# A change to a kernel

A Trainium2 kernel in raw Bass. Each change is traced through the code before it is run; then its result is given, and at the end why.

## The inputs

From the reference program:

~~~python
kernel_name = 'mk_perceiver_d2_seqx_r8_6b68b2'
~~~

The reference program's inputs, by name, type and shape:

~~~text
x: float32 [32, 64, 128]
ctx_768: float32 [32, 128, 96]
mask_BxS2_bf1: bool [32, 128]
L0_xattn_Wq: float32 [128, 1024]
L0_xattn_Wk: float32 [96, 1024]
L0_xattn_Wv: float32 [96, 1024]
L0_xattn_Wo: float32 [1024, 128]
L0_xattn_bo: float32 [128]
L0_attn_A_log: float32 [128, 16]
L0_attn_Dp: float32 [128]
L0_attn_W_xproj: float32 [128, 160]
L0_attn_b_xproj: float32 [160]
L0_attn_W_out: float32 [128, 128]
L0_attn_b_out: float32 [128]
L0_ffn_Wr: float32 [8, 128]
L0_ffn_A: float32 [8, 64, 128]
L0_ffn_Bw: float32 [8, 128, 64]
L1_xattn_Wq: float32 [128, 128]
L1_xattn_Wk: float32 [96, 128]
L1_xattn_Wv: float32 [96, 128]
L1_xattn_Wo: float32 [128, 128]
L1_attn_W: float32 [128, 384]
L1_ffn_q_node_w: float32 [15, 128]
L1_ffn_q_node_b: float32 [15]
L1_ffn_q_w1: float32 [16, 128, 64]
L1_ffn_q_b1: float32 [16, 64]
L1_ffn_q_w2: float32 [16, 64, 128]
L1_ffn_q_b2: float32 [16, 128]
L1_ffn_k_node_w: float32 [15, 128]
L1_ffn_k_node_b: float32 [15]
L1_ffn_k_w1: float32 [16, 128, 64]
L1_ffn_k_b1: float32 [16, 64]
L1_ffn_k_w2: float32 [16, 64, 128]
L1_ffn_k_b2: float32 [16, 128]
L1_ffn_v_node_w: float32 [15, 128]
L1_ffn_v_node_b: float32 [15]
L1_ffn_v_w1: float32 [16, 128, 64]
L1_ffn_v_b1: float32 [16, 64]
L1_ffn_v_w2: float32 [16, 64, 128]
L1_ffn_v_b2: float32 [16, 128]
~~~

## The kernel

This version passes the check below. Parts that the changes do not touch are left out, as marked.

~~~python
from contextlib import ExitStack
import numpy as np
import concourse.bass as bass
from concourse import mybir
F32 = mybir.dt.float32
BF16 = mybir.dt.bfloat16
U8 = mybir.dt.uint8
ALU = mybir.AluOpType
ACT = mybir.ActivationFunctionType
AX = mybir.AxisListType
P = 128
EPS = 1e-5
BIG = 1e30
MASK_NEG = -9000000000000000.0
STOP = 99
def wait(eng, sem, value):
    if isinstance(value, int) and value <= 0:
        return
    eng.wait_ge(sem, value)
def build(nc, A, out):
    B, S, D = 32, 64, 128
    KEYS, CD = 128, 96
    H = 16
    T = B * S // P
    CH = 4
    CT = T // CH
    CW = CT * P
    NS = 16
    E, R = 8, 64
    LV, LW = 16, 64
    NB = LV * LW // P
    NN = 15
    XA_SCALE = (64 ** -0.5, 8 ** -0.5)
    D_SCALE = float(D) ** -0.5
    with ExitStack() as ctx:
        def sb(name, shape, dt=F32):
            return ctx.enter_context(nc.sbuf_tensor(name, shape, dt))
        def sem(name):
            return ctx.enter_context(nc.semaphore(name))
        bank = [ctx.enter_context(nc.psum_tensor(f"bank{n}", [P, 1024], F32)) for n in range(4)]
        def ps(n):
            return bank[n // 2][:, 512 * (n % 2):512 * (n % 2) + 512]
        x = sb("x_sb", [P, T, D])
        xnT = sb("xnT", [P, T * P])
        ident = sb("ident", [P, P])
        ones = sb("ones", [1, P])
        st6 = sb("st6", [P, T, 6])
        mean = sb("mean", [P, T])
        lnv = sb("lnv", [P, 3, T])
        rstd = sb("rstd", [P, T])
        std = sb("std", [P, T])
        xn = sb("xn", [P, 2, CT, D])
        epsc = sb("epsc", [P, 1])
        onec = sb("onec", [P, 1])
        rows = sb("rows", [1, 3 * P])
        ctxT = sb("ctxT", [CD, B * KEYS])
        cx = sb("cx", [P, 4, CD])
        M = sb("M", [P, H, CD])
        N = sb("N", [CD, H, P])
        hmask = sb("hmask", [P, H])
        pool = sb("pool", [P, 17920])
        def at(o, shape, parts=P, dt=F32):
            n = int(np.prod(shape))
            words = n * (2 if dt is BF16 else 4) // 4
            v = pool[0:parts, o:o + words]
            if dt is not F32:
                v = v.bitcast(dt)
            if len(shape) == 2:
                v = v.rearrange("p (a b) -> p a b", b=shape[1])
            elif len(shape) == 3:
                v = v.rearrange("p (a b c) -> p a b c", b=shape[1], c=shape[2])
            return v
        qmT = [at(2048 * n, (2, H, S)) for n in range(2)]
        OT = [at(4096 + 2048 * n, (H, P), CD) for n in range(2)]
        prob = [at(8192 + 1024 * n, (8, KEYS)) for n in range(2)]
        PT = [at(10240 + 1024 * n, (8, P)) for n in range(2)]
# ... lines 77 to 129 left out
        wqkv = at(0, (384,))
# ... lines 131 to 141 left out
        w1 = sb("w1", [P, 3, LV * LW])
# ... lines 143 to 146 left out
        nb = sb("nb", [1, 3 * NN])
        hT = [at(7168 + 4096 * n, (NB, CW)) for n in range(2)]
        dec = at(15360, (T, 3, NN))
        selt = sb("selt", [P, T, 3, 32])
        lvl = at(16128, (T * 3, 8))
        selT = sb("selT", [96, T * P])
        seln = at(16512, (T * P,), 96, BF16)
        lselb = sb("lselb", [96, NB, P], BF16)
        s_phase = sem("phase_done")
        ld = {n: sem("ld_" + n) for n in ("x", "w0", "ctx", "msk", "w1", "scan", "moe", "l1x", "wqkv", "tree")}
        cx_in = [sem(f"cx_in{n}") for n in range(4)]
        s_out = sem("out_written")
        names = {}
        def S_(name):
            if name not in names:
                names[name] = sem(name)
            return names[name]
        phases = [0] * 5
        def end_phase(eng, k):
            phases[k] += 1
            eng.drain().then_inc(s_phase, 1)
            eng.wait_ge(s_phase, 5 * phases[k])
        def pt_bank(layer, hh):
            return ps(6 if layer and hh else 4)
        block = ctx.enter_context(nc.Block())
        @block.sync
        def _(sp):
            sp.dma_start(x[:], A["x"]).then_inc(ld["x"], 16)
            for t, n in ((wqT, "l0_wqT"), (wkT, "l0_wkT"), (wvT, "l0_wvT"), (wo, "l0_wo"), (rows[:, 0:P], "l0_bo")):
                sp.dma_start(t, A[n]).then_inc(ld["w0"], 16)
            sp.dma_start(ctxT[0:CD, :], A["ctxT"]).then_inc(ld["ctx"], 16)
            for t, n in ((wx[:], "wx"), (wout[:], "wout"), (bx[:], "bx_d"), (bbc[:], "bx_bc"), (alog[:], "alog"),
                         (dp[:], "dp"), (rows[:, P:2 * P], "bout")):
                sp.dma_start(t, A[n]).then_inc(ld["scan"], 16)
            sp.dma_start(wrT[:], A["wrT"]).then_inc(ld["moe"], 16)
            for t, n in ((wq1, "l1_wq"), (wk1, "l1_wk"), (wv1, "l1_wv"), (wo1, "l1_wo")):
                sp.dma_start(t[:], A[n]).then_inc(ld["l1x"], 16)
            for n, name in enumerate("qkv"):
                sp.dma_start(w1[:, n, :], A[name + "_w1"]).then_inc(ld["tree"], 16)
                sp.dma_start(w2[:, n], A[name + "_w2"]).then_inc(ld["tree"], 16)
                sp.dma_start(b1[:, n], A[name + "_b1"]).then_inc(ld["tree"], 16)
                sp.dma_start(b2[32 * n:32 * n + LV, :], A[name + "_b2"]).then_inc(ld["tree"], 16)
                sp.dma_start(nw[:, NN * n:NN * n + NN], A[name + "_nw"]).then_inc(ld["tree"], 16)
                sp.dma_start(nb[:, NN * n:NN * n + NN], A[name + "_nb"]).then_inc(ld["tree"], 16)
            def contexts(layer):
                uses, first = ((2, 4), (1, 0))[layer]
                def load(b, n):
                    if layer == 0:
                        src = A["ctx"][:, bass.ds(b, 1), :].rearrange("p a c -> p (a c)")
                        sp.dma_start(cx[:, n, :], src).then_inc(cx_in[n], 16)
                    else:
                        sp.dma_start(cxT[:, n, :], A["ctxT"][:, bass.ds(b * KEYS, KEYS)]).then_inc(cx_in[n], 16)
                for n in range(4):
                    load(n, n)
                with sp.Fori(0, B // 4 - 1) as i:
                    for n in range(4):
                        sp.wait_ge(S_("xa_o0" if layer == 0 else "xa_v1"), uses * (4 * i + n + 1) + first)
                        load(4 * i + 4 + n, n)
            end_phase(sp, 0)
            contexts(0)
            def stop():
                sp.wait_ge(ld["scan"], 112); sp.wait_ge(ld["tree"], 288); sp.wait_ge(ld["l1x"], 64); sp.wait_ge(ld["moe"], 16)
                sp.dma_start(out, x[:]).then_inc(s_out, 16)
                sp.wait_ge(s_out, 16)
            for k in range(2):
                end_phase(sp, 0)
                if STOP == k: return stop()
            sp.dma_start(aT, A["aT"]).then_inc(ld["moe"], 16)
            sp.dma_start(bw, A["bw"]).then_inc(ld["moe"], 16)
            end_phase(sp, 0)
            if STOP == 2: return stop()
            sp.dma_start(msk8, A["mask"]).then_inc(ld["msk"], 16)
            contexts(1)
            end_phase(sp, 0)
            if STOP == 3: return stop()
            sp.dma_start(wqkv, A["wqkv"]).then_inc(ld["wqkv"], 16)
            end_phase(sp, 0)
            if STOP == 4: return stop()
            end_phase(sp, 0)
            end_phase(sp, 0)
            sp.dma_start(out, x[:]).then_inc(s_out, 16)
            sp.wait_ge(s_out, 16)
        @block.gpsimd
        def _(g):
            g.memset(ident[:], 0.0).then_inc(S_("g0"), 1)
            g.memset(hmask[:], 1.0).then_inc(S_("g0"), 1)
            g.memset(bselb[:], 0.0).then_inc(S_("g0"), 1)
# ... lines 234 to 236 left out
            g.memset(ones[:], 1.0).then_inc(S_("g0"), 1)
            g.memset(epsc[:], EPS).then_inc(S_("g0"), 1)
            g.memset(onec[:], 1.0).then_inc(S_("g0"), 1)
            g.memset(selt[:], 0.0).then_inc(S_("g0"), 1)
# ... lines 241 to 256 left out
                            pattern=[[P, 4], [1, P]], channel_multiplier=-R).then_inc(S_("g1"), 1)
            g.wait_ge(S_("g1"), 6)
            g.affine_select(out=esel[:], in_=esel[:], compare_op=ALU.is_ge, fill=0.0, base=R - 1,
                            pattern=[[-P, 4], [-1, P]], channel_multiplier=R).then_inc(S_("g1"), 1)
            ls = lselb[:].rearrange("p k (u m) -> p k u m", u=2)
            for n in range(3):
                g.affine_select(out=ls, in_=ls, compare_op=ALU.not_equal, fill=1.0, base=-32 * n,
                                pattern=[[-2, NB], [-1, 2], [0, LW]], channel_multiplier=1).then_inc(S_("g1"), 1)
                g.wait_ge(S_("g1"), 8 + n)
            def normalise(layer):
                recip, done = S_(f"xa_recip{layer}"), S_(f"xa_prob{layer}")
                g.sem_inc(done, 2)
                with g.Fori(0, T) as t:
                    for u in range(2):
                        g.wait_ge(recip, 2 * t + u + 1)
                        g.tensor_tensor(prob[u], prob[u], rs[:, u, :, None].broadcast_to([P, 8, KEYS]),
                                        ALU.mult).then_inc(done, 1)
            end_phase(g, 1)
            normalise(0)
            end_phase(g, 1)
            if STOP == 0: return
            for n in range(NS):
                g.wait_ge(S_("sc_abar0"), n + 1)
                g.memset(abar[n % 2][:, 0:2048:S], 0.0).then_inc(S_("sc_abar"), 1)
            end_phase(g, 1)
            if STOP == 1: return
            end_phase(g, 1)
            if STOP == 2: return
            normalise(1)
            end_phase(g, 1)
            if STOP == 3: return
            g.memset(pd, 0.0).then_inc(S_("pd_zero"), 1)
            g.memset(keep, 1.0).then_inc(S_("g3"), 1)
            g.wait_ge(S_("g3"), 1)
            for u in range(2):
                ku = keep[64 * u:64 * u + 64, :]
                g.affine_select(out=ku, in_=ku, compare_op=ALU.is_ge, fill=0.0, base=0,
                                pattern=[[1, S]], channel_multiplier=-1).then_inc(S_("keep"), 1)
            end_phase(g, 1)
            if STOP == 4: return
            end_phase(g, 1)
            if STOP == 5: return
            end_phase(g, 1)
        @block.tensor
        def _(pe):
            def norm_transposes(k):
                if k == 0:
                    pe.wait_ge(S_("consts"), 1)
                with pe.Fori(0, CH // 2) as i:
                    for u in range(2):
                        pe.wait_ge(S_("ln_ev"), CH * k + 2 * i + u + 1)
                        for m in range(CT):
                            pe.wait_ge(S_("ln_xn"), T * k + CT * (2 * i + u) + m + 1)
                            tr = pe.transpose(ps(u)[:, P * m:P * m + P], xn[:, u, m, :], ident[:])
                        tr.then_inc(S_("ln_tr"), 1)
            def turns(layer, tb, u, hh):
                if tb is None:
                    return
                b = 2 * tb + u
                if hh == 0:
                    pe.wait_ge(S_(f"xa_prob{layer}"), b + 3)
                pe.wait_ge(S_(f"xa_ptev{layer}"), 2 * b + hh + 1)
                for j in range(4):
                    mm = pe.transpose(pt_bank(layer, hh)[:, P * j:P * j + P], prob[u][:, 4 * hh + j, :], ident[:])
                mm.then_inc(S_(f"xa_pt{layer}"), 1)
            def xattn0():
                pe.wait_ge(ld["w0"], 16 * 5)
                for c in range(4):
                    for h in range(4 * c, 4 * c + 4):
# ... lines 326 to 331 left out
                    mm.then_inc(S_("xa_n"), 1)
                pe.wait_ge(ld["ctx"], 16)
                pe.wait_ge(S_("xa_w"), 8)
                pe.sem_inc(S_("xa_y0"), 2)
                pe.sem_inc(S_("xa_o0"), 4)
                q_out, sc_free = S_("xa_qev0"), S_("xa_exp0")
                def body(tq, ta, tb, f):
                    def queries(c):
                        if tq is None:
                            return
                        wait(pe, q_out, 4 * tq + c)
                        for h in range(4):
                            mm = pe.matmul(ps(6)[0:CD, P * h:P * h + P], M[:, 4 * c + h, :],
                                           xnT[:, bass.ds(tq * P, P)], start=True, stop=True)
                        mm.then_inc(S_("xa_q0"), 1)
                    def scores(u, hh):
                        if ta is None:
                            return
                        if hh == 0:
                            pe.wait_ge(q_out, 4 * ta + 4)
                            pe.wait_ge(sc_free, 2 * ta + u + 1)
                        kv = ctxT[:, bass.ds((2 * ta + u) * KEYS, KEYS)]
                        for j in range(4 * hh, 4 * hh + 4):
                            mm = pe.matmul(bank[u][:, P * j:P * j + P],
                                           qmT[f][0:CD, u, 2 * j:2 * j + 2, :].rearrange("p a b -> p (a b)"), kv,
                                           start=True, stop=True)
                        if hh == 1:
                            mm.then_inc(S_("xa_sc0"), 1)
                    def values(u, hh):
                        if tb is None:
                            return
                        b = 2 * tb + u
                        slot = 2 * (1 - f) + u
                        if hh == 0:
                            pe.wait_ge(cx_in[slot], 16 * group[0] + 16)
                        pe.wait_ge(S_("xa_ptev0"), 2 * b + hh + 2)
                        pe.wait_ge(S_("xa_oev0"), 2 * b + hh + 1)
                        pe.matmul(ps(5)[0:CD, :], cx[:, slot, :], PT[u][:, 4 * hh:4 * hh + 4, :],
                                  start=True, stop=True).then_inc(S_("xa_o0"), 1)
                    def project():
                        if tb is None:
                            return
                        pe.wait_ge(S_("xa_add0"), tb + 1)
                        pe.wait_ge(S_("xa_oev0"), 4 * tb + 4)
                        pe.matmul(ps(7)[:, 0:P], ones[:], rows[:, 0:P], start=True, stop=False)
                        for h in range(H):
                            if h == H // 2:
                                pe.wait_ge(S_("xa_oev0"), 4 * tb + 5)
                            mm = pe.matmul(ps(7)[:, 0:P], OT[1 - f][:, h, :], N[:, h, :], start=False, stop=(h == H - 1))
                        mm.then_inc(S_("xa_y0"), 1)
                    for u in range(2):
                        turns(0, tb, u, 0)
                        queries(2 * u)
                        scores(u, 0)
                        turns(0, tb, u, 1)
                        scores(u, 1)
                        values(u, 0)
                        queries(2 * u + 1)
                        values(u, 1)
                    project()
# ... lines 392 to 412 left out
                def body(tq, ta, tb, f):
                    def queries():
                        if tq is None:
                            return
                        wait(pe, S_("xa_add1"), tq - 1)
                        wait(pe, S_("xa_qev1"), tq)
                        pe.matmul(ps(7)[:, P:2 * P], wq1[:], xnT[:, bass.ds(tq * P, P)], start=True, stop=True).then_inc(S_("xa_q1"), 1)
                    def scores(u, hh):
                        if ta is None:
                            return
                        if hh == 0:
                            pe.wait_ge(S_("xa_qev1"), ta + 1)
                            pe.wait_ge(S_("xa_exp1"), 2 * ta + u + 1)
                        off = (2 * ta + u) * KEYS
                        for j in range(4 * hh, 4 * hh + 4):
                            rows_j = bank[u][:, P * j:P * j + P]
                            pe.matmul(rows_j, onesb[:], mrow[:, bass.ds(off, KEYS)], start=True, stop=False)
                            mm = pe.matmul(rows_j, qmT[f][:, u, 2 * j:2 * j + 2, :].rearrange("p a b -> p (a b)"),
                                           kTx[:, bass.ds(off, KEYS)], start=False, stop=True)
                        if hh == 1:
                            mm.then_inc(S_("xa_sc1"), 1)
                    def project_values(u):
                        if tb is None:
                            return
                        slot = 2 * (1 - f) + u
                        pe.wait_ge(cx_in[slot], 16 * (B // 4) + 16 * group[0] + 16)
                        pe.wait_ge(S_("xa_oev1"), 2 * tb + u + 1)
                        pe.matmul(ps(5)[:, 0:P], cxT[:, slot, :], wv1[:], start=True, stop=True).then_inc(S_("xa_v1"), 1)
                    def values(u):
                        if tb is None:
                            return
                        b = 2 * tb + u
                        pe.wait_ge(S_("xa_vev1"), b + 1)
                        pe.wait_ge(S_("xa_ptev1"), 2 * b + 4)
                        for g in range(4):
                            mm = pe.matmul(ps(5)[32 * g:32 * g + 32, 0:4 * S], vs[:, u, 32 * g:32 * g + 32],
                                           PT[u][:, 2 * g:2 * g + 2, :], start=True, stop=True)
                        mm.then_inc(S_("xa_o1"), 1)
                    def project():
                        if tb is None:
                            return
                        pe.wait_ge(S_("xa_add1"), tb + 1)
                        pe.wait_ge(S_("xa_oev1"), 2 * tb + 3)
                        if tq is not None:
                            pe.wait_ge(S_("xa_qev1"), tq + 1)
                        for m in range(4):
                            mm = pe.matmul(ps(7)[:, 0:P], Om[1 - f][:, m, :], wo1[:], start=(m == 0), stop=(m == 3))
                        mm.then_inc(S_("xa_y1"), 1)
                    for u in range(2):
                        turns(1, tb, u, 0)
                        turns(1, tb, u, 1)
                        if u == 0:
                            queries()
                        project_values(u)
                        scores(u, 0)
                        scores(u, 1)
                        values(u)
                    project()
# ... lines 471 to 523 left out
            norm_transposes(2)
            pe.wait_ge(S_("ln_ev"), 3 * CH + 2)
            pe.wait_ge(ld["moe"], 48)
            pe.matmul(ps(7)[0:B, 0:E], xnT[:, 0:2048:S], wrT[:], start=True, stop=True).then_inc(S_("me_lg"), 1)
            pe.wait_ge(S_("me_gate"), 1)
            pe.transpose(ps(7)[0:E, 64:64 + B], gate[:], ident[0:B, 0:B]).then_inc(S_("me_gT"), 1)
            pe.wait_ge(S_("me_gTs"), 1)
            for k in range(4):
                mm = pe.matmul(ps(7)[:, 128 + B * k:128 + B * k + B], esel[:, k, :], gT[:], start=True, stop=True)
            mm.then_inc(S_("me_gx"), 1)
            for c in range(CH):
                for k in range(4):
                    n = 4 * c + k
                    if n >= 2:
                        pe.wait_ge(S_("me_mev"), n - 1)
                    pe.matmul(ps(n % 2), aT[:, k, :], xnT[:, CW * c:CW * c + CW], start=True, stop=True).then_inc(S_("me_m"), 1)
                pe.wait_ge(S_("me_mev"), 4 * c + 4)
                for t in range(CT):
# ... lines 542 to 548 left out
            norm_transposes(3)
            pe.wait_ge(S_("ln_ev"), 4 * CH + 2)
            xattn1()
            end_phase(pe, 2)
            if STOP == 3: return
            def attend(k):
# ... lines 555 to 558 left out
                mm.then_inc(S_("at_sc"), 1)
                pe.wait_ge(S_("at_p"), 2 * k + 2)
                for c in range(CH):
                    for t in range(CT):
                        mm = pe.transpose(ps(2 + c)[:, P * t:P * t + P], pd[:, CT * c + t, :], ident[:])
                    mm.then_inc(S_("at_pt"), 1)
                for c in range(CH):
                    pe.wait_ge(S_("at_ptev"), CH * k + c + 1)
                    if c >= 2:
                        pe.wait_ge(S_("at_add"), CH * k + c - 1)
                    for t in range(CT):
                        mm = pe.matmul(ps(6 + c % 2)[:, P * t:P * t + P], pdT[:, CT * c + t, :], v[:, CT * c + t, :],
                                       start=True, stop=True)
                    mm.then_inc(S_("at_y"), 1)
            norm_transposes(4)
            pe.wait_ge(S_("ln_ev"), 5 * CH + 2)
            pe.wait_ge(ld["wqkv"], 16)
            for c in range(CH):
                for w in range(2):
# ... lines 578 to 592 left out
            norm_transposes(5)
            pe.wait_ge(S_("ln_ev"), 6 * CH + 2)
            pe.wait_ge(ld["tree"], 16 * 18)
            for t in range(T):
                o = ps(2 + t // 8)[:, 48 * (t % 8):48 * (t % 8) + 3 * NN]
# ... lines 598 to 607 left out
            def hidden(g2):
                c, w = divmod(g2, 3)
                r = slice(32 * w, 32 * w + LV)
                for k in range(NB):
                    n = NB * g2 + k
                    if n >= 4:
                        pe.wait_ge(S_("lf_h0" if n % 2 == 0 else "lf_h1"), (n - 4) // 2 + 1)
                    pe.matmul(ps(n % 4), lselb[r, k, :], seln[r, CW * c:CW * c + CW], start=True, stop=False)
                    pe.matmul(ps(n % 4), w1[:, w, P * k:P * k + P], xnT[:, CW * c:CW * c + CW], start=False,
                              stop=True).then_inc(S_("lf_pre"), 1)
# ... lines 618 to 642 left out
                    leaves_out(g2 - 1)
            pe.wait_ge(S_("lf_oev"), 12)
            end_phase(pe, 2)
            if STOP == 5: return
            attend(1)
            end_phase(pe, 2)
            if STOP == 6: return
        @block.vector
        def _(dve):
            def layernorm(k):
                if k == 0:
                    dve.wait_ge(ld["x"], 16)
                with dve.Fori(0, CH) as i:
                    for m in range(CT):
                        t = CT * i + m
                        dve.bn_stats(st6[:, bass.ds(t, 1), :].rearrange("p a b -> p (a b)"),
                                     x[:, bass.ds(t, 1), :].rearrange("p a b -> p (a b)")).then_inc(S_("ln_st"), 1)
                me, ve, mo, vo = (st6[:, :, n] for n in (1, 2, 4, 5))
                dve.wait_ge(S_("ln_st"), T * (k + 1))
                dve.tensor_tensor(lnv[:, 0], me, mo, ALU.subtract).then_inc(S_("ln_a"), 1)
                dve.tensor_tensor(lnv[:, 1], ve, vo, ALU.add).then_inc(S_("ln_a"), 1)
                dve.tensor_tensor(lnv[:, 2], me, mo, ALU.add).then_inc(S_("ln_a"), 1)
                dve.wait_ge(S_("ln_a"), 5 * k + 3)
                dve.tensor_tensor(lnv[:, 0], lnv[:, 0], lnv[:, 0], ALU.mult).then_inc(S_("ln_a"), 1)
                dve.tensor_scalar(mean[:], lnv[:, 2], 0.5, None, ALU.mult).then_inc(S_("ln_a"), 1)
                dve.wait_ge(S_("ln_a"), 5 * k + 5)
                dve.scalar_tensor_tensor(out=lnv[:, 1], in0=lnv[:, 1], scalar=4.0 / D, in1=lnv[:, 0],
                                         op0=ALU.mult, op1=ALU.add).then_inc(S_("ln_mv"), 1)
                dve.wait_ge(S_("ln_std"), k + 1)
                dve.reciprocal(rstd[:], std[:]).then_inc(S_("ln_r"), 1)
                dve.wait_ge(S_("ln_r"), k + 1)
                with dve.Fori(0, CH // 2) as i:
                    for u in range(2):
                        dve.wait_ge(S_("ln_ev"), CH * k + 2 * i + u + 1)
                        for m in range(CT):
                            t = CT * (2 * i + u) + m
                            dve.tensor_scalar(xn[:, u, m, :], x[:, bass.ds(t, 1), :].rearrange("p a b -> p (a b)"),
                                              mean[:, bass.ds(t, 1)], rstd[:, bass.ds(t, 1)],
                                              ALU.subtract, ALU.mult).then_inc(S_("ln_xn"), 1)
            def xattn(layer):
                n_q, n_o = ((4, 2), (1, 1))[layer]
                def sl(name):
                    return S_(f"xa_{name}{layer}")
                if layer == 0:
                    for c in range(4):
                        dve.wait_ge(S_("xa_m"), c + 1)
                        dve.tensor_scalar(M[:, 4 * c:4 * c + 4, :], ps(c)[:, 0:4 * CD].rearrange("p (a b) -> p a b", b=CD),
                                          XA_SCALE[0], None, ALU.mult).then_inc(S_("xa_w"), 1)
                        dve.wait_ge(S_("xa_n"), c + 1)
                        dve.tensor_copy(N[:, 4 * c:4 * c + 4, :],
                                        ps(4 + c)[0:CD, :].rearrange("p (a b) -> p a b", b=P)).then_inc(S_("xa_w"), 1)
                else:
                    dve.wait_ge(S_("consts"), 2)
                    dve.tensor_reduce(gmask[:], hmask[:].rearrange("p (g m) -> p m g", m=4), AX.X, ALU.add).then_inc(S_("gmask"), 1)
                    dve.wait_ge(S_("gmask"), 1)
                    dve.tensor_scalar(hmask[:], hmask[:], XA_SCALE[1], None, ALU.mult).then_inc(S_("gmask"), 1)
                    dve.wait_ge(ld["msk"], 16)
                    dve.tensor_scalar(mrow, msk8, -1.0, BIG, ALU.add, ALU.mult).then_inc(S_("xa_mask"), 1)
                    for c in range(0, 8):
                        dve.wait_ge(S_("xa_k"), c + 1)
                        dve.tensor_copy(kTx[:, CW * c:CW * c + CW], ps(6 + c % 2)).then_inc(S_("xa_kev"), 1)
                    dve.wait_ge(S_("gmask"), 2)
                dve.sem_inc(sl("oev"), 1)
                dve.sem_inc(sl("add"), 1)
                def body(tq, ta, tb, f):
                    def queries(c):
                        if tq is None or c >= n_q:
                            return
                        dve.wait_ge(sl("q"), n_q * tq + c + 1)
                        wait(dve, sl("sc"), 2 * tq - 2)
                        if layer == 0:
                            dve.tensor_copy(qmT[1 - f][0:CD, :, 4 * c:4 * c + 4, :].rearrange("p u h t -> p h u t"),
                                            ps(6)[0:CD, :].rearrange("p (h u t) -> p h u t", u=2, t=S)).then_inc(sl("qev"), 1)
                        else:
                            q = ps(7)[:, P:2 * P].rearrange("p (u t) -> p u t", t=S)
                            dve.tensor_tensor(qmT[1 - f], q[:, :, None, :].broadcast_to([P, 2, H, S]),
                                              hmask[:, None, :, None].broadcast_to([P, 2, H, S]), ALU.mult).then_inc(sl("qev"), 1)
                    def maxima(u):
                        if ta is None:
                            return
                        dve.wait_ge(sl("sc"), 2 * ta + u + 1)
                        dve.tensor_reduce(nmx[:, u, :], bank[u][:, :].rearrange("p (j k) -> p j k", k=KEYS), AX.X, ALU.max,
                                          negate=True).then_inc(sl("mx"), 1)
                    def reciprocals(t, u):
                        if t is None:
                            return
                        dve.wait_ge(sl("exp"), 2 * t + u + 3)
                        dve.wait_ge(sl("prob"), 2 * t + u + 1)
                        dve.reciprocal(rs[:, u, :], sm[:, u, :]).then_inc(sl("recip"), 1)
                    def outputs(u, hh):
                        if tb is None or hh >= n_o:
                            return
                        b = 2 * tb + u
                        dve.wait_ge(sl("o"), (2 * b + hh + 5) if layer == 0 else b + 3)
                        if u == 0 and hh == 0:
                            dve.wait_ge(sl("y"), tb + 1)
                        if layer == 0:
                            dve.tensor_copy(OT[1 - f][:, 8 * hh:8 * hh + 8, 64 * u:64 * u + 64],
                                            ps(5)[0:CD, :].rearrange("p (h t) -> p h t", t=S)).then_inc(sl("oev"), 1)
                        else:
                            dve.tensor_tensor(Om[1 - f][:, :, 64 * u:64 * u + 64],
                                              ps(5)[:, 0:4 * S].rearrange("p (h t) -> p h t", t=S),
                                              gmask[:, :, None].broadcast_to([P, 4, S]), ALU.mult).then_inc(sl("oev"), 1)
                    def own_values(u):
                        if tb is None or layer == 0:
                            return
                        dve.wait_ge(sl("v"), 2 * tb + u + 1)
                        dve.wait_ge(sl("o"), 2 * tb + u + 1)
                        dve.tensor_copy(vs[:, u, :], ps(5)[:, 0:P]).then_inc(sl("vev"), 1)
                    def add():
                        if tb is None:
                            return
                        dve.wait_ge(sl("y"), tb + 3)
                        xt = x[:, bass.ds(tb, 1), :].rearrange("p a b -> p (a b)")
                        dve.tensor_tensor(xt, ps(7)[:, 0:P], xt, ALU.add).then_inc(sl("add"), 1)
                    if layer == 0:
                        for u in range(2):
                            reciprocals((tb, ta)[u], 1 - u)
                            queries(2 * u)
                            maxima(u)
                            outputs(u, 0)
                            queries(2 * u + 1)
                            outputs(u, 1)
                    else:
                        own_values(0)
# ... lines 768 to 774 left out
                        outputs(1, 0)
                    add()
                body(0, None, None, 1)
                body(1, 0, None, 0)
                with dve.Fori(0, T // 2 - 1) as i:
                    body(2 * i + 2, 2 * i + 1, 2 * i, 1)
                    body(2 * i + 3, 2 * i + 2, 2 * i + 1, 0)
                body(None, T - 1, T - 2, 1)
                body(None, None, T - 1, 0)
            layernorm(0)
            end_phase(dve, 3)
            if STOP == -1: return
            xattn(0)
            end_phase(dve, 3)
            if STOP == 0: return
            layernorm(1)
            dve.wait_ge(ld["scan"], 16 * 7)
            dve.tensor_scalar(ddp[:], ident[:], dp[:, 0:1], None, ALU.mult).then_inc(S_("ddp"), 1)
            dve.wait_ge(S_("ln_ev"), 2 * CH + 2)
            for c in range(CH):
                cc = slice(CW * c, CW * c + CW)
                dve.wait_ge(S_("sc_t"), c + 1)
                dve.tensor_scalar(delta[:, cc], ps(c % 2), bx[:, 0:1], 0.0, ALU.add, ALU.max).then_inc(S_("sc_d0"), 1)
                dve.wait_ge(S_("sc_bc"), c + 1)
                if c:
                    dve.wait_ge(S_("sc_sp"), 5 * c)
                dve.tensor_scalar(bcf, ps(2 + c % 2)[0:32, :], bbc[:, 0:1], None, ALU.add).then_inc(S_("sc_bcf"), 1)
                dve.wait_ge(S_("sc_bcf"), c + 1)
                dve.tensor_copy(bcs[0:32, cc], bcf).then_inc(S_("sc_sp"), 1)
                dve.wait_ge(S_("sc_sp"), 5 * c + 1)
                dve.tensor_tensor(bcr, bcf, bcs[0:32, cc], ALU.subtract).then_inc(S_("sc_sp"), 1)
                dve.wait_ge(S_("sc_sp"), 5 * c + 2)
                dve.tensor_copy(bcs[32:64, cc], bcr).then_inc(S_("sc_sp"), 1)
                dve.wait_ge(S_("sc_sp"), 5 * c + 3)
                dve.tensor_copy(bcf, bcs[32:64, cc]).then_inc(S_("sc_sp"), 1)
                dve.wait_ge(S_("sc_sp"), 5 * c + 4)
                dve.tensor_tensor(bcf, bcr, bcf, ALU.subtract).then_inc(S_("sc_sp"), 1)
                dve.wait_ge(S_("sc_sp"), 5 * c + 5)
                dve.tensor_copy(bcs[64:96, cc], bcf).then_inc(S_("sc_split"), 1)
                dve.wait_ge(S_("sc_split"), c + 1)
            for c in range(CH):
                cc = slice(CW * c, CW * c + CW)
                dve.wait_ge(S_("sc_ln"), c + 1)
                dve.wait_ge(S_("sc_d0"), c + 1)
                dve.tensor_tensor(delta[:, cc], delta[:, cc], tmp[c], ALU.add).then_inc(S_("sc_delta"), 1)
                dve.wait_ge(S_("sc_delta"), c + 1)
                dve.tensor_tensor(du[:, cc], delta[:, cc], xnT[:, cc], ALU.mult).then_inc(S_("sc_du"), 1)
            for k in range(4 * NS + 1):
                n, c = divmod(k, 4)
                if k < 4 * NS:
                    cc = slice(CW * c, CW * c + CW)
                    dve.wait_ge(S_("sc_b"), k + 1)
                    if k == 0:
                        dve.wait_ge(S_("sc_du"), CH)
                    dve.tensor_tensor(bxs[k % 2], ps(k % 2), du[:, cc], ALU.mult).then_inc(S_("sc_bx"), 1)
                if k:
                    m = k - 1
                    dve.wait_ge(S_("sc_c"), m + 1)
                    dve.wait_ge(S_("sc_h"), m + 1)
                    if m >= 2:
                        dve.wait_ge(S_("sc_acc"), m - 1)
                    dve.tensor_tensor(hc[m % 2], ps(2 + m % 2), hs[m % 2], ALU.mult).then_inc(S_("sc_hc"), 1)
                if k < 4 * NS:
                    dve.wait_ge(S_("sc_bx"), k + 1)
                    dve.wait_ge(S_("sc_abar"), n + 1)
                    if k >= 2:
                        dve.wait_ge(S_("sc_hc"), k - 1)
                    dve.tensor_tensor_scan(hs[k % 2], abar[n % 2][:, cc], bxs[k % 2], 0.0, ALU.mult, ALU.add).then_inc(S_("sc_h"), 1)
            for c in range(CH):
                dve.wait_ge(S_("sc_out"), c + 1)
                xt = x[:, CT * c:CT * c + CT, :].rearrange("p a b -> p (a b)")
                dve.tensor_tensor(xt, ps(c), xt, ALU.add)
            end_phase(dve, 3)
            if STOP == 1: return
            layernorm(2)
            link = [0]
            def chain(ins):
                ins.then_inc(S_("chain"), 1)
                link[0] += 1
                dve.wait_ge(S_("chain"), link[0])
            dve.wait_ge(S_("me_lg"), 1)
# ... lines 856 to 871 left out
            chain(dve.reciprocal(lmx[:, 1:2], lmx[:, 1:2]))
            dve.tensor_scalar(gate[:], gate[:], lmx[:, 1:2], None, ALU.mult).then_inc(S_("me_gate"), 1)
            dve.wait_ge(S_("me_gT"), 1)
            dve.tensor_copy(gT[:], ps(7)[0:E, 64:64 + B]).then_inc(S_("me_gTs"), 1)
            dve.wait_ge(S_("me_gx"), 1)
            chain(dve.tensor_copy(gx[:], ps(7)[:, 128:128 + 4 * B].rearrange("p (k b) -> p k b", b=B)))
            for c in range(CH):
                for k in range(4):
                    n = 4 * c + k
                    dve.wait_ge(S_("me_m"), n + 1)
                    if k == 0 and c >= 2:
                        dve.wait_ge(S_("me_y"), c - 1)
                    dve.tensor_tensor(midT[c % 2][:, k, :].rearrange("p (b s) -> p b s", s=S),
                                      ps(n % 2).rearrange("p (b s) -> p b s", s=S),
                                      gx[:, k, 8 * c:8 * c + 8, None].broadcast_to([P, 8, S]), ALU.mult).then_inc(S_("me_mev"), 1)
            for c in range(CH):
                dve.wait_ge(S_("me_y"), c + 1)
                xt = x[:, CT * c:CT * c + CT, :].rearrange("p a b -> p (a b)")
                dve.tensor_tensor(xt, ps(2 + c), xt, ALU.add)
            end_phase(dve, 3)
            if STOP == 2: return
            layernorm(3)
            xattn(1)
            end_phase(dve, 3)
            if STOP == 3: return
            def attend(k):
                def chunk(c):
                    return slice(8 * c, 8 * c + 8)
# ... lines 900 to 911 left out
                chain(dve.tensor_reduce(asm[:], sc, AX.X, ALU.add))
                chain(dve.reciprocal(ars[:], asm[:]))
                dve.wait_ge(S_("pd_zero"), k + 1)
                for u in range(2):
                    r = slice(64 * u, 64 * u + 64)
                    dve.tensor_tensor(pd[r, :, 64 * u:64 * u + 64], sc[r], ars[r, :, None].broadcast_to([64, T, S]),
                                      ALU.mult).then_inc(S_("at_p"), 1)
                for c in range(CH):
                    dve.wait_ge(S_("at_y"), CH * k + c + 1)
                    xt = x[:, CT * c:CT * c + CT, :].rearrange("p a b -> p (a b)")
                    dve.tensor_tensor(xt, ps(6 + c % 2), xt, ALU.add).then_inc(S_("at_add"), 1)
            layernorm(4)
            for c in range(CH):
                dve.wait_ge(S_("sa_v"), c + 1)
                dve.tensor_copy(v[:, CT * c:CT * c + CT, :], ps(2 + c).rearrange("p (a b) -> p a b", b=D)).then_inc(S_("sa_vev"), 1)
            attend(0)
            end_phase(dve, 3)
            if STOP == 4: return
            layernorm(5)
            dve.wait_ge(S_("tr_sc"), 1)
# ... lines 932 to 948 left out
            for c in range(CH):
                dve.wait_ge(S_("tr_st"), c + 1)
                dve.tensor_copy(selT[:, CW * c:CW * c + CW], ps(4 + c)[0:96, :]).then_inc(S_("tr_selT"), 1)
                dve.tensor_scalar(seln[:, CW * c:CW * c + CW], ps(4 + c)[0:96, :], -1.0, BIG, ALU.add,
                                  ALU.mult).then_inc(S_("tr_selT"), 1)
            for g2 in range(3 * CH + 1):
                if g2 < 3 * CH:
# ... lines 956 to 962 left out
                if g2:
# ... lines 964 to 969 left out
                    else:
                        dve.tensor_copy(v[:, CT * c:CT * c + CT, :], o.rearrange("p (a b) -> p a b", b=D)).then_inc(S_("lf_oev"), 1)
            end_phase(dve, 3)
            if STOP == 5: return
            dve.memset(pd, 0.0).then_inc(S_("pd_zero"), 1)
            attend(1)
            end_phase(dve, 3)
            if STOP == 6: return
        @block.scalar
        def _(act):
            def layernorm(k):
                if k == 0:
                    act.wait_ge(S_("g0"), 11)
                    act.sem_inc(S_("ln_ev"), 2)
                act.wait_ge(S_("ln_mv"), k + 1)
                act.activation(std[:], lnv[:, 1], ACT.Sqrt, bias=epsc[:, 0:1], scale=0.25).then_inc(S_("ln_std"), 1)
                with act.Fori(0, CH // 2) as i:
                    for u in range(2):
                        c = 2 * i + u
                        act.wait_ge(S_("ln_tr"), CH * k + c + 1)
                        act.copy(xnT[:, bass.ds(c * CW, CW)], ps(u)).then_inc(S_("ln_ev"), 1)
            def xattn(layer):
                def sl(name):
                    return S_(f"xa_{name}{layer}")
                act.sem_inc(sl("ptev"), 1 + layer)
                act.sem_inc(sl("exp"), 2)
                def body(ta, tb):
                    def exponentials(u):
                        if ta is None:
                            return
                        b = 2 * ta + u
                        act.wait_ge(sl("mx"), b + 1)
                        wait(act, sl("pt"), 2 * b - 2)
                        for j in range(8):
                            ex = act.activation(prob[u][:, j, :], bank[u][:, P * j:P * j + P], ACT.Exp,
                                                bias=nmx[:, u, j:j + 1], accum_out=sm[:, u, j:j + 1])
                        ex.then_inc(sl("exp"), 1)
                    def turned(u, hh):
                        if tb is None:
                            return
                        b = 2 * tb + u
                        act.wait_ge(sl("pt"), 2 * b + hh + 1)
                        act.wait_ge(sl("o"), (2 * b + hh + 1) if layer == 0 else b + 1)
                        act.copy(PT[u][:, 4 * hh:4 * hh + 4, :],
                                 pt_bank(layer, hh).rearrange("p (j r) -> p j r", r=P)).then_inc(sl("ptev"), 1)
                    turned(0, 0)
                    turned(0, 1)
                    exponentials(0)
                    turned(1, 0)
                    turned(1, 1)
                    exponentials(1)
                body(0, None)
                with act.Fori(0, T // 2 - 1) as i:
                    body(2 * i + 1, 2 * i)
                    body(2 * i + 2, 2 * i + 1)
                body(T - 1, T - 2)
                body(None, T - 1)
# ... lines 1027 to 1066 left out
            def attend(k):
                act.wait_ge(S_("at_sub"), k + 1)
                act.activation(sc, sc, ACT.Exp).then_inc(S_("at_exp"), 1)
                for c in range(CH):
                    act.wait_ge(S_("at_pt"), CH * k + c + 1)
                    act.copy(pdT[:, CT * c:CT * c + CT, :], ps(2 + c).rearrange("p (a b) -> p a b", b=P)).then_inc(S_("at_ptev"), 1)
# ... lines 1073 to 1095 left out
def kernel(**inputs):
    import concourse.bacc as bacc
    from concourse.bass_utils import run_bass_kernel_spmd as run
    def a(name):
        return np.asarray(inputs[name])
    T, B, D = 16, 32, 128
# ... lines 1102 to 1106 left out
    def blocks(m, rows=128):
        return m.reshape(-1, rows, m.shape[-1]).transpose(1, 0, 2)
# ... lines 1109 to 1138 left out
    for name, m in w.items():
        arrays["in_" + name] = m = np.ascontiguousarray(m)
        aps[name] = nc.dram_tensor("in_" + name, m.shape, mybir.dt.from_np(m.dtype), kind="ExternalInput").ap()
    out = nc.dram_tensor("out_0", (128, T, D), F32, kind="ExternalOutput").ap()
# ... lines 1143 to 1146 left out
~~~

## The check

Each version is built for the chip and then run in the instruction-level simulator with its race detector on. The run must end, and the outputs must be finite and agree with the reference within bounds. A version can fail by a data race, a semaphore race, a deadlock, NaN or inf, wrong values, a read of memory that it has not written, or a refusal by the build. The simulator fills memory that was never written with NaN and refuses most reads of bytes that still belong to an earlier tile.

## Change 1, to the kernel above

~~~diff
--- before.py
+++ after.py
@@ -51,6 +51,7 @@
         std = sb("std", [P, T])
         xn = sb("xn", [P, 2, CT, D])
         epsc = sb("epsc", [P, 1])
+        warm = sb("warm", [P, 16])
         onec = sb("onec", [P, 1])
         rows = sb("rows", [1, 3 * P])
         ctxT = sb("ctxT", [CD, B * KEYS])
@@ -153,7 +154,7 @@
         seln = at(16512, (T * P,), 96, BF16)
         lselb = sb("lselb", [96, NB, P], BF16)
         s_phase = sem("phase_done")
-        ld = {n: sem("ld_" + n) for n in ("x", "w0", "ctx", "msk", "w1", "scan", "moe", "l1x", "wqkv", "tree")}
+        ld = {n: sem("ld_" + n) for n in ("x0", "x1", "x2", "x3", "w0", "ctx", "msk", "w1", "scan", "moe", "l1x", "wqkv", "tree")}
         cx_in = [sem(f"cx_in{n}") for n in range(4)]
         s_out = sem("out_written")
         names = {}
@@ -171,7 +172,8 @@
         block = ctx.enter_context(nc.Block())
         @block.sync
         def _(sp):
-            sp.dma_start(x[:], A["x"]).then_inc(ld["x"], 16)
+            for c in range(CH):
+                sp.dma_start(x[:, CT * c:CT * c + CT, :], A["x"][:, CT * c:CT * c + CT, :]).then_inc(ld[f"x{c}"], 16)
             for t, n in ((wqT, "l0_wqT"), (wkT, "l0_wkT"), (wvT, "l0_wvT"), (wo, "l0_wo"), (rows[:, 0:P], "l0_bo")):
                 sp.dma_start(t, A[n]).then_inc(ld["w0"], 16)
             sp.dma_start(ctxT[0:CD, :], A["ctxT"]).then_inc(ld["ctx"], 16)
@@ -263,6 +265,14 @@
                 g.affine_select(out=ls, in_=ls, compare_op=ALU.not_equal, fill=1.0, base=-32 * n,
                                 pattern=[[-2, NB], [-1, 2], [0, LW]], channel_multiplier=1).then_inc(S_("g1"), 1)
                 g.wait_ge(S_("g1"), 8 + n)
+            def layernorm(k):
+                g.wait_ge(S_("ln_r"), k + 1)
+                for c in range(CH):
+                    g.wait_ge(S_("ln_ev"), CH * k + c + 1)
+                    for m in range(CT // 2, CT):
+                        t = CT * c + m
+                        g.tensor_scalar(xn[:, c % 2, m, :], x[:, t, :], mean[:, t:t + 1], rstd[:, t:t + 1],
+                                        ALU.subtract, ALU.mult).then_inc(S_("ln_xng"), 1)
             def normalise(layer):
                 recip, done = S_(f"xa_recip{layer}"), S_(f"xa_prob{layer}")
                 g.sem_inc(done, 2)
@@ -271,20 +281,25 @@
                         g.wait_ge(recip, 2 * t + u + 1)
                         g.tensor_tensor(prob[u], prob[u], rs[:, u, :, None].broadcast_to([P, 8, KEYS]),
                                         ALU.mult).then_inc(done, 1)
+            layernorm(0)
             end_phase(g, 1)
             normalise(0)
             end_phase(g, 1)
             if STOP == 0: return
+            layernorm(1)
             for n in range(NS):
                 g.wait_ge(S_("sc_abar0"), n + 1)
                 g.memset(abar[n % 2][:, 0:2048:S], 0.0).then_inc(S_("sc_abar"), 1)
             end_phase(g, 1)
             if STOP == 1: return
+            layernorm(2)
             end_phase(g, 1)
             if STOP == 2: return
+            layernorm(3)
             normalise(1)
             end_phase(g, 1)
             if STOP == 3: return
+            layernorm(4)
             g.memset(pd, 0.0).then_inc(S_("pd_zero"), 1)
             g.memset(keep, 1.0).then_inc(S_("g3"), 1)
             g.wait_ge(S_("g3"), 1)
@@ -294,6 +309,7 @@
                                 pattern=[[1, S]], channel_multiplier=-1).then_inc(S_("keep"), 1)
             end_phase(g, 1)
             if STOP == 4: return
+            layernorm(5)
             end_phase(g, 1)
             if STOP == 5: return
             end_phase(g, 1)
@@ -302,13 +318,13 @@
             def norm_transposes(k):
                 if k == 0:
                     pe.wait_ge(S_("consts"), 1)
-                with pe.Fori(0, CH // 2) as i:
-                    for u in range(2):
-                        pe.wait_ge(S_("ln_ev"), CH * k + 2 * i + u + 1)
-                        for m in range(CT):
-                            pe.wait_ge(S_("ln_xn"), T * k + CT * (2 * i + u) + m + 1)
-                            tr = pe.transpose(ps(u)[:, P * m:P * m + P], xn[:, u, m, :], ident[:])
-                        tr.then_inc(S_("ln_tr"), 1)
+                for c in range(CH):
+                    pe.wait_ge(S_("ln_ev"), CH * k + c + 1)
+                    for m in range(CT):
+                        done, half = ("ln_xn", m) if m < CT // 2 else ("ln_xng", m - CT // 2)
+                        pe.wait_ge(S_(done), (CH * k + c) * CT // 2 + half + 1)
+                        tr = pe.transpose(ps(c % 2)[:, P * m:P * m + P], xn[:, c % 2, m, :], ident[:])
+                    tr.then_inc(S_("ln_tr"), 1)
             def turns(layer, tb, u, hh):
                 if tb is None:
                     return
@@ -565,7 +581,7 @@
                 for c in range(CH):
                     pe.wait_ge(S_("at_ptev"), CH * k + c + 1)
                     if c >= 2:
-                        pe.wait_ge(S_("at_add"), CH * k + c - 1)
+                        pe.wait_ge(S_("x_add"), CH * (2 + k) + c - 1)
                     for t in range(CT):
                         mm = pe.matmul(ps(6 + c % 2)[:, P * t:P * t + P], pdT[:, CT * c + t, :], v[:, CT * c + t, :],
                                        start=True, stop=True)
@@ -649,14 +665,19 @@
             if STOP == 6: return
         @block.vector
         def _(dve):
+            def statistics(t):
+                tile = bass.ds(t, 1)
+                dve.bn_stats(st6[:, tile, :].rearrange("p a b -> p (a b)"),
+                             x[:, tile, :].rearrange("p a b -> p (a b)")).then_inc(S_("ln_st"), 1)
+            def add_chunk(c, y):
+                xt = x[:, CT * c:CT * c + CT, :].rearrange("p a b -> p (a b)")
+                dve.tensor_tensor(xt, y, xt, ALU.add).then_inc(S_("x_add"), 1)
+                adds[0] += 1
+                dve.wait_ge(S_("x_add"), adds[0])
+                for t in range(CT * c, CT * c + CT):
+                    statistics(t)
+            adds = [0]
             def layernorm(k):
-                if k == 0:
-                    dve.wait_ge(ld["x"], 16)
-                with dve.Fori(0, CH) as i:
-                    for m in range(CT):
-                        t = CT * i + m
-                        dve.bn_stats(st6[:, bass.ds(t, 1), :].rearrange("p a b -> p (a b)"),
-                                     x[:, bass.ds(t, 1), :].rearrange("p a b -> p (a b)")).then_inc(S_("ln_st"), 1)
                 me, ve, mo, vo = (st6[:, :, n] for n in (1, 2, 4, 5))
                 dve.wait_ge(S_("ln_st"), T * (k + 1))
                 dve.tensor_tensor(lnv[:, 0], me, mo, ALU.subtract).then_inc(S_("ln_a"), 1)
@@ -671,14 +692,12 @@
                 dve.wait_ge(S_("ln_std"), k + 1)
                 dve.reciprocal(rstd[:], std[:]).then_inc(S_("ln_r"), 1)
                 dve.wait_ge(S_("ln_r"), k + 1)
-                with dve.Fori(0, CH // 2) as i:
-                    for u in range(2):
-                        dve.wait_ge(S_("ln_ev"), CH * k + 2 * i + u + 1)
-                        for m in range(CT):
-                            t = CT * (2 * i + u) + m
-                            dve.tensor_scalar(xn[:, u, m, :], x[:, bass.ds(t, 1), :].rearrange("p a b -> p (a b)"),
-                                              mean[:, bass.ds(t, 1)], rstd[:, bass.ds(t, 1)],
-                                              ALU.subtract, ALU.mult).then_inc(S_("ln_xn"), 1)
+                for c in range(CH):
+                    dve.wait_ge(S_("ln_ev"), CH * k + c + 1)
+                    for m in range(CT // 2):
+                        t = CT * c + m
+                        dve.tensor_scalar(xn[:, c % 2, m, :], x[:, t, :], mean[:, t:t + 1], rstd[:, t:t + 1],
+                                          ALU.subtract, ALU.mult).then_inc(S_("ln_xn"), 1)
             def xattn(layer):
                 n_q, n_o = ((4, 2), (1, 1))[layer]
                 def sl(name):
@@ -755,6 +774,8 @@
                         dve.wait_ge(sl("y"), tb + 3)
                         xt = x[:, bass.ds(tb, 1), :].rearrange("p a b -> p (a b)")
                         dve.tensor_tensor(xt, ps(7)[:, 0:P], xt, ALU.add).then_inc(sl("add"), 1)
+                        dve.wait_ge(sl("add"), tb + 2)
+                        statistics(tb)
                     if layer == 0:
                         for u in range(2):
                             reciprocals((tb, ta)[u], 1 - u)
@@ -781,6 +802,10 @@
                     body(2 * i + 3, 2 * i + 2, 2 * i + 1, 0)
                 body(None, T - 1, T - 2, 1)
                 body(None, None, T - 1, 0)
+            for c in range(CH):
+                dve.wait_ge(ld[f"x{c}"], 16)
+                for t in range(CT * c, CT * c + CT):
+                    statistics(t)
             layernorm(0)
             end_phase(dve, 3)
             if STOP == -1: return
@@ -842,8 +867,7 @@
                     dve.tensor_tensor_scan(hs[k % 2], abar[n % 2][:, cc], bxs[k % 2], 0.0, ALU.mult, ALU.add).then_inc(S_("sc_h"), 1)
             for c in range(CH):
                 dve.wait_ge(S_("sc_out"), c + 1)
-                xt = x[:, CT * c:CT * c + CT, :].rearrange("p a b -> p (a b)")
-                dve.tensor_tensor(xt, ps(c), xt, ALU.add)
+                add_chunk(c, ps(c))
             end_phase(dve, 3)
             if STOP == 1: return
             layernorm(2)
@@ -886,8 +910,7 @@
                                       gx[:, k, 8 * c:8 * c + 8, None].broadcast_to([P, 8, S]), ALU.mult).then_inc(S_("me_mev"), 1)
             for c in range(CH):
                 dve.wait_ge(S_("me_y"), c + 1)
-                xt = x[:, CT * c:CT * c + CT, :].rearrange("p a b -> p (a b)")
-                dve.tensor_tensor(xt, ps(2 + c), xt, ALU.add)
+                add_chunk(c, ps(2 + c))
             end_phase(dve, 3)
             if STOP == 2: return
             layernorm(3)
@@ -918,8 +941,11 @@
                                       ALU.mult).then_inc(S_("at_p"), 1)
                 for c in range(CH):
                     dve.wait_ge(S_("at_y"), CH * k + c + 1)
-                    xt = x[:, CT * c:CT * c + CT, :].rearrange("p a b -> p (a b)")
-                    dve.tensor_tensor(xt, ps(6 + c % 2), xt, ALU.add).then_inc(S_("at_add"), 1)
+                    if k == 0:
+                        add_chunk(c, ps(6 + c % 2))
+                    else:
+                        xt = x[:, CT * c:CT * c + CT, :].rearrange("p a b -> p (a b)")
+                        dve.tensor_tensor(xt, ps(6 + c % 2), xt, ALU.add).then_inc(S_("x_add"), 1)
             layernorm(4)
             for c in range(CH):
                 dve.wait_ge(S_("sa_v"), c + 1)
@@ -981,13 +1007,14 @@
                 if k == 0:
                     act.wait_ge(S_("g0"), 11)
                     act.sem_inc(S_("ln_ev"), 2)
+                act.activation(warm[:, k:k + 1], epsc[:, 0:1], ACT.Sqrt)
                 act.wait_ge(S_("ln_mv"), k + 1)
                 act.activation(std[:], lnv[:, 1], ACT.Sqrt, bias=epsc[:, 0:1], scale=0.25).then_inc(S_("ln_std"), 1)
-                with act.Fori(0, CH // 2) as i:
-                    for u in range(2):
-                        c = 2 * i + u
-                        act.wait_ge(S_("ln_tr"), CH * k + c + 1)
-                        act.copy(xnT[:, bass.ds(c * CW, CW)], ps(u)).then_inc(S_("ln_ev"), 1)
+                if k < 5:
+                    act.activation(warm[:, 8 + k:9 + k], epsc[:, 0:1], ACT.Exp)
+                for c in range(CH):
+                    act.wait_ge(S_("ln_tr"), CH * k + c + 1)
+                    act.copy(xnT[:, c * CW:c * CW + CW], ps(c % 2)).then_inc(S_("ln_ev"), 1)
             def xattn(layer):
                 def sl(name):
                     return S_(f"xa_{name}{layer}")
~~~

### Trace

1. Hunks in order.
 - `warm` [P,16] F32 is added, 64 bytes per partition.
 - `ld["x"]` becomes `x0`..`x3`; the load of `x` is split into four DMAs of 4 tiles.
 - GpSimd gains `layernorm(k)`, k=0..5, writing `xn[:, c % 2, 2:4]` and raising `ln_xng`.
 - `norm_transposes` is unrolled and waits on `ln_xn` for m<2, `ln_xng` otherwise.
 - PE `attend` waits on `x_add` instead of `at_add`.
 - DVE: `statistics`, `add_chunk` and the counter `adds`; `layernorm` loses its `bn_stats` loop and keeps m=0,1; xattn's `add()` gains a wait and `statistics(tb)`; the scan, MoE and attend adds use `x_add`.
 - ACT: two warm-up activations per layernorm, and an unrolled evacuation loop.

2. Load of `x`. Each DMA has its own semaphore raised by 16, and DVE waits `ld[f"x{c}"], 16` before the four `statistics` of chunk c. The DMA page of the Trainium skill warns that two in-flight DMAs sharing one semaphore can satisfy a wait early; that cannot happen here, since nothing is shared. Does GpSimd read `x` before it lands? It waits `ln_r >= 1`, which DVE raises after all four load waits. Closed by `g.wait_ge(S_("ln_r"), k + 1)`. The removed `ld["x"]` has no other printed use.

3. Count of `ln_st` against `T * (k + 1)`. The initial loop gives 16 for k=0. Attention 0 adds one per tile, tb=0..15, giving 32 for k=1. The scan's four `add_chunk` calls give 48, MoE 64, attention 1 80, `attend(0)` 96 for k=5. `attend(1)` takes the else branch and adds none; no layernorm follows. All six totals match.

4. RAW on `x` before `statistics`. The Vector page warns that same-engine program order does not make a read-after-write safe. In xattn, `sem_inc(sl("add"), 1)` then one increment per tile: after tile 0 the value is 2, and the wait is tb+2=2; middle tile 7 gives 9 and waits 9; last tile 15 gives 17 and waits 17. In `add_chunk` the Python counter runs 1..4, 5..8, 9..12, outside any Fori, and each add raises `x_add` once. Both waits are exact. `adds = [0]` is bound before any call.

5. `st6` is now rewritten during an earlier phase's tail. Could this overwrite statistics still being read? Readers are the first three `lnv` ops, and DVE waits `ln_a, 5 * k + 3` before going on. Closed there. The `ln_a` total per k stays five.

6. PE's replaced wait. For k=0, c=2 it asks `x_add >= 4*2+1 = 9`: eight from scan and MoE plus chunk 0, which read bank 6. c=3 asks 10, chunk 1. For k=1, c=2 asks 13: twelve plus chunk 0 of `attend(1)`, whose else branch also raises `x_add`. c=3 asks 14. The bank reuse is guarded as before. Parts of `attend` are left out; no printed line still waits on `at_add`.

7. Transposes. `(CH * k + c) * CT // 2 + half + 1` parses as ((4k+c)*4)//2 = 2(4k+c). First trip k=0, c=0: m=0,1 ask `ln_xn` 1, 2; m=2,3 ask `ln_xng` 1, 2. Middle k=2, c=1: base 18, asks 19, 20. Last k=5, c=3: base 46, asks 47, 48; each engine issues 2*4*6=48 in total. Each semaphore has one raising engine. GpSimd cores can run apart, but the increment fires on completion of all eight cores according to the GPSIMD page, so the awaited tile has landed.

8. Slot reuse of `xn`. `ln_ev` starts at 2. GpSimd asks 4k+c+1: for c=2, k=0 it asks 3, meaning one evacuation, chunk 0, whose transposes preceded `ln_tr` and ACT's copy. So slot 0 is free. For k=1, c=0 asks 5 and the standing value is 6. c=3 asks 4k+4, i.e. chunk 1 evacuated. DVE and GpSimd write m=0,1 and m=2,3: disjoint bytes.

9. `mean` and `rstd` on GpSimd. `mean` is complete before DVE's wait 5k+5, which precedes `ln_mv`, ACT's `std`, and `ln_r`. Their next writes come after `end_phase`, where GpSimd drains. Ordered both ways.

10. Does GpSimd still read `x` while the same phase adds to it? In k=3, DVE's attention add needs `y` from PE, and PE reaches `xattn1()` only after `norm_transposes(3)` awaited all `ln_xng`. For k=1 and k=2 the adds wait `sc_out` and `me_y`, behind the same transposes; for k=4, `at_y`. `layernorm(0)` and `layernorm(5)` also finish before PE leaves its transposes. The chain closes each.

11. Deadlock. GpSimd now runs `layernorm(k)` before `normalise(1)`, the `abar` memsets and the `pd` memset. Its inputs `ln_r` and `ln_ev` come from DVE, ACT and PE lines that precede any need for `xa_prob1`, `sc_abar` or `pd_zero`. In phase 0 the constant-building printed before it is already issued, so nothing PE waits for sits behind `layernorm(0)` there. No cycle appears; the number of `end_phase` calls per engine is unchanged.

12. Operand legality. GpSimd's `tensor_scalar` touches only SBUF: `x`, `xn`, and two [P,1] F32 pointer scalars of one dtype. No PSUM operand. All shapes are [P,128].

13. Warm-ups. `epsc` is covered by `act.wait_ge(S_("g0"), 11)`, standing before the first one. Sqrt(1e-5) and Exp(1e-5) are finite. Columns k=0..5 and 8..12 are distinct, within 16, and never read. They alter no semaphore. ACT's static copies keep `ln_tr` at 4k+c+1 and the same banks.

14. Weighing: every changed count agrees and every moved read has an ordered writer. The riskiest new access is GpSimd's write and read pair on `xn` and `x`, closed by its `ln_ev` wait and PE's `ln_xng` wait. The remaining doubt lies in left-out lines. The forecast is a pass.

Verdict before the run: it passes the check (chance of passing: 90 in 100).

### Result

The version passed the check.

## Why change 1 passed

A near version failed with a semaphore race:

~~~text
SemaphoreRace: DVE (I-3017) waits for semaphore $101 ld_x >= 16, which can be met by SP (I-52) (incremented it to 16) and also by SP (I-55) (incremented it to 64): on hardware the wait may pass after either.
~~~

From that version to this one:

~~~diff
--- before.py
+++ after.py
@@ -155,5 +155,5 @@
         lselb = sb("lselb", [96, NB, P], BF16)
         s_phase = sem("phase_done")
-        ld = {n: sem("ld_" + n) for n in ("x", "w0", "ctx", "msk", "w1", "scan", "moe", "l1x", "wqkv", "tree")}
+        ld = {n: sem("ld_" + n) for n in ("x0", "x1", "x2", "x3", "w0", "ctx", "msk", "w1", "scan", "moe", "l1x", "wqkv", "tree")}
         cx_in = [sem(f"cx_in{n}") for n in range(4)]
         s_out = sem("out_written")
@@ -174,5 +174,5 @@
         def _(sp):
             for c in range(CH):
-                sp.dma_start(x[:, CT * c:CT * c + CT, :], A["x"][:, CT * c:CT * c + CT, :]).then_inc(ld["x"], 16)
+                sp.dma_start(x[:, CT * c:CT * c + CT, :], A["x"][:, CT * c:CT * c + CT, :]).then_inc(ld[f"x{c}"], 16)
             for t, n in ((wqT, "l0_wqT"), (wkT, "l0_wkT"), (wvT, "l0_wvT"), (wo, "l0_wo"), (rows[:, 0:P], "l0_bo")):
                 sp.dma_start(t, A[n]).then_inc(ld["w0"], 16)
@@ -804,5 +804,5 @@
                 body(None, None, T - 1, 0)
             for c in range(CH):
-                dve.wait_ge(ld["x"], 16 * (c + 1))
+                dve.wait_ge(ld[f"x{c}"], 16)
                 for t in range(CT * c, CT * c + CT):
                     statistics(t)
~~~

The easiest place to break was the split load of `x`. DVE takes `statistics` of chunk 0 while the other three DMAs may still be in flight, so its wait must mean that chunk 0 itself has landed. The line that keeps it right is `.then_inc(ld[f"x{c}"], 16)`, paired with `dve.wait_ge(ld[f"x{c}"], 16)`: each semaphore has one DMA, whose full increment is 16.

The near version put all four DMAs on `ld["x"]` and waited `16 * (c + 1)`. Its message says that `ld_x >= 16` can be met by SP (I-52) and also by SP (I-55), which takes it to 64. I-52 and I-55 are likely the loads of chunks 0 and 3. The message does not report stale bytes, only that the wait may pass after either.

The rule is in the message and on the Trainium skill's DMA page: completion is not FIFO per issuing engine, and two DMAs in flight sharing one semaphore can fill each other's count. In the near version, only the last wait, for 64, needed every increment.

The older kernel used one `ld["x"]` safely because one DMA raised it. The other new accesses are ordered by counts that agree: `ln_xn` and `ln_xng` both reach 48, and `x_add` asks 9 and 10, then 13 and 14.

The trace in hindsight. The forecast was right. Step 2 decided it: it named the shared-semaphore hazard and closed it with one semaphore per chunk, which is where the near version failed. Step 14 ranked the `xn` and `x` accesses of GpSimd above it, and those are closed by steps 7 to 10.

Step 1 is false in "two warm-up activations per layernorm": the Exp one stands under `if k < 5`, so k=5 has one and the total is 11, as the columns in step 13 show.

Steps 6, 11 and 13 lean on left-out lines (`attend`, the constant building, the increments that make `g0` reach 11). The pass settles those for the simulator only; a run on a chip is not run.

To carry over. When one load is split into several DMAs so that work can start on the first piece, check that each wait for a piece names a semaphore on which every increment that the wait does not count is ordered after the wait, or after the increments that the wait counts.
